# A change to a kernel

A Trainium2 kernel in raw Bass. Each change is traced through the code before it is run; then its result is given, and at the end why.

## The inputs

From the reference program:

~~~python
kernel_name = 'mk_lm_tower_d1_tok_ids1024_r4_3b4d46'
~~~

The reference program's inputs, by name, type and shape:

~~~text
x: int32 [16, 256]
L0_tok_emb: float32 [8000, 256]
L0_tok_w_o: float32 [256, 256]
L0_tok_w1: float32 [256, 1024]
L0_tok_b1: float32 [1024]
L0_tok_w2: float32 [1024, 256]
L0_tok_b2: float32 [256]
L0_tok_gamma1: float32 [256]
L0_tok_beta1: float32 [256]
L0_tok_gamma2: float32 [256]
L0_tok_beta2: float32 [256]
L0_attn_WQ: float32 [256, 256]
L0_attn_bQ: float32 [256]
L0_attn_WK: float32 [256, 256]
L0_attn_bK: float32 [256]
L0_attn_WV: float32 [256, 256]
L0_attn_bV: float32 [256]
L0_attn_WO: float32 [16, 256]
L0_attn_bO: float32 [256]
L0_ffn_Wg: float32 [256, 8]
L0_ffn_W1: float32 [8, 256, 1024]
L0_ffn_b1: float32 [8, 1024]
L0_ffn_W2: float32 [8, 1024, 256]
L0_ffn_b2: float32 [8, 256]
~~~

## The kernel

This version passes the check below. Parts that the changes do not touch are left out, as marked.

~~~python
from contextlib import ExitStack
import concourse.bass as bass
from concourse import mybir
P = 128
ALU = mybir.AluOpType
ACT = mybir.ActivationFunctionType
F32 = mybir.dt.float32
F32R = mybir.dt.float32r
BF16 = mybir.dt.bfloat16
I32 = mybir.dt.int32
AX_X = mybir.AxisListType.X
EPS = 1e-5
MASKED = -400000.0
ROW_EXTRA = 4
# ... lines 15 to 33 stand in the diff
    V, D = emb.shape
    F = w1.shape[1]
    E, _, MF = mW1.shape
    HD = WO.shape[0]
    H = D // HD
    T = S // P
    C2 = D // P
    NF = F // P
    N = B * S
    CAP = -(-N // E)
    CT = CAP // P
    G = H // 4
# ... lines 46 to 48 left out
    NR = len(RING)
# ... lines 50 to 53 left out
    with ExitStack() as ctx:
        def sb(name, shape, dt=F32):
            return ctx.enter_context(nc.sbuf_tensor(name, shape, dt))
        def sem(name):
            return ctx.enter_context(nc.semaphore(name))
        bank = [ctx.enter_context(nc.psum_tensor(f"bank{k}", [P, 512], F32))[:] for k in range(8)]
# ... lines 60 to 64 left out
        before = sb("before", [P, P], BF16)
# ... lines 66 to 73 left out
        wk_sb = sb("wk_sb", [P, C2, D])
# ... lines 75 to 80 left out
        ROWS = dict(gamma1=0, beta1=1, b2=2, gamma2=3, beta2=4, bV=5, bO=6, bQ=7, bK=8)
        rows = sb("rows", [P, len(ROWS), D])
# ... lines 83 to 93 left out
        values = {s: sb(f"values_{s}", [P, T, H, 32]) for s in ("tok", "att")}
        xq_parts = sb("xq_parts", [P, T, NB, 5, 2 * HD], F32R)
        k_parts = sb("k_parts", [P, T, NB, 4, 2 * HD], F32R)
        unsplit = sb("unsplit", [P, T, D])
        QS = {s: sb(f"QS_{s}", [P, NB, S], F32R) for s in ("tok", "att")}
        KS = {s: sb(f"KS_{s}", [P, NB, 2, S], F32R) for s in ("tok", "att")}
        blockmax = sb("blockmax", [P, 3, H])
        negmax = sb("negmax", [P, T, H])
        negmaxT = sb("negmaxT", [P, G, S], F32R)
        prob = sb("prob", [P, 2, 4, 512])
        CU = sb("CU", [P, G, S])
        recip = sb("recip", [P, T, H])
        ctxn = sb("ctxn", [P, T, H, HD])
        feats = sb("feats", [P, 4, C2, S])
        ctxnT, x1T, h1T, h2T = (feats[:, k] for k in range(4))
        hid = sb("hid", [P, NF, CAP])
        resid = sb("resid", [P, T, D])
        normed = sb("normed", [P, T, D])
# ... lines 112 to 117 stand in the diff
        NORMS = ("x1", "y", "h1", "h2")
        stats = sb("stats", [P, T, 6])
        mv = {k: sb(f"mv_{k}", [P, T, 2]) for k in NORMS}
        rstd = {k: sb(f"rstd_{k}", [P, T]) for k in NORMS}
        shift = {k: sb(f"shift_{k}", [P, T]) for k in NORMS}
        var = sb("var", [P, T])
        halved = sb("halved", [P, T], I32)
        corr = sb("corr", [P, T])
        zsum = sb("zsum", [P, T, HD])
        zT = sb("zT", [HD, S])
        h2row = sb("h2row", [P, T, ROW])
        tokid = sb("tokid", [P, T], I32)
# ... lines 130 to 152 left out
        mb2_sb, yb = scaled, unsplit
# ... lines 154 to 163 left out
        ring_filled = sem("ring_filled")
        ring_read = sem("ring_read")
# ... lines 166 to 170 left out
        ctx_turned = {s: sem(f"ctx_turned_{s}") for s in ("tok", "att")}
        ctx_normed = {s: sem(f"ctx_normed_{s}") for s in ("tok", "att")}
        turned = {s: sem(f"turned_{s}") for s in ("tok", "att")}
        stacked = {s: sem(f"stacked_{s}") for s in ("tok", "att")}
        values_ready = {s: sem(f"values_ready_{s}") for s in ("tok", "att")}
        gathered = sem("gathered")
        x_split, x_parts = sem("x_split"), sem("x_parts")
        ctxnT_turned = sem("ctxnT_turned")
        ctxnT_ready = sem("ctxnT_ready")
        attn_out = sem("attn_out")
        x_added = sem("x_added")
        x1_stats = sem("x1_stats")
        x1_normed = sem("x1_normed")
        x1_turned = sem("x1_turned")
        x1T_ready = sem("x1T_ready")
        x1b_ready = sem("x1b_ready")
        up_done = sem("up_done")
        relu_act = sem("relu_act")
# ... lines 189 to 196 stand in the diff
        h1_turned = sem("h1_turned")
        h1T_ready = sem("h1T_ready")
        h1b_ready = sem("h1b_ready")
        q_proj, k_proj, v_proj = sem("q_proj"), sem("k_proj"), sem("v_proj")
        q_ready, k_ready = sem("q_ready"), sem("k_ready")
        q_split, k_split = sem("q_split"), sem("k_split")
        q_parted, k_parted = sem("q_parted"), sem("k_parted")
        z_ready = sem("z_ready")
        z_turned = sem("z_turned")
        zT_ready = sem("zT_ready")
        z_out = sem("z_out")
        h2_ready = sem("h2_ready")
# ... lines 209 to 236 left out
        def after(eng, semaphore, value):
            if not isinstance(value, int) or value > 0:
                eng.wait_ge(semaphore, value)
        def after_apart(eng, semaphore, value):
            if not isinstance(value, int) or value > 0:
                eng.wait_ge(semaphore, value)
                eng.sem_inc(passed, 1)
        def count(i, lag, per, c):
            return i * per + (c - lag * per)
        def run_count(s, i, per, c):
            if isinstance(i, int) and i in (0, B):
                return (2 * i - (i == B)) * per + c
            return i * (2 * per) + ((-1 if s == "tok" else 0) * per + c)
        def first_run(i, per, c):
            return run_count("att" if isinstance(i, int) and i == B else "tok", i, per, c)
# ... lines 252 to 263 left out
        def _(sp):
# ... lines 265 to 271 left out
            for k, r in enumerate((gamma1, beta1, b2, gamma2, beta2, bV, bO, bQ, bK)):
                load(rows[:, k, :], r.rearrange("(a d) -> a d", a=1).to_broadcast([P, D]))
# ... lines 274 to 277 left out
            load(wk_sb[:], WK.rearrange("(c p) n -> p c n", p=P))
# ... lines 279 to 303 left out
        def _(pool):
# ... lines 305 to 339 left out
            def link(ins, i):
                ins.then_inc(pool_step, 1)
                steps[1] += 1
                after_apart(pool, pool_step, i * steps[0] + steps[1])
            def gather(i, now):
                link(pool.tensor_copy(gidx[:], idx_all[:, bass.ds(i * T, T)]), now)
# ... lines 346 to 348 left out
            def take_values(i):
                after_apart(pool, gathered, count(i, 0, T * DMA, T * DMA))
                pool.tensor_copy(values["tok"][:, :, :, 0:HD],
                                 xg[:].rearrange("p t (h d) -> p t h d", h=H)).then_inc(values_ready["tok"], 1)
            pool.wait_ge(ids_ready, 1)
            gather(0, 0)
            take_values(0)
            pool.dma_start(slots_dram.rearrange("(p s) r -> p s r", p=P),
                           empty[:].rearrange("p (a r) -> p a r", a=1).to_broadcast([P, E * CAP // P, ROW])
                           ).then_inc(scattered, DMA)
            pool.wait_ge(loaded, N_LOADS * DMA)
            pool.wait_ge(vec_const, 10)
            pool.wait_ge(scattered, DMA)
            def iteration(i, on):
                tok, att, routed = on
                at_start = steps[1]
                if tok:
                    after_apart(pool, values_ready["tok"], count(i, 0, 1, 1))
# ... lines 367 to 380 stand in the diff
                    for t in range(T):
                        ins = pool.tensor_tensor(h1b[:, t, :], h1[:, t, :], bo16[:], ALU.add)
                    ins.then_inc(h1b_ready, 1)
                if tok:
                    after_apart(pool, x_added, count(i, 0, 1, 1))
                    take_values(i + 1)
                    after_apart(pool, x1_normed, count(i, 0, 1, 1))
                    for t in range(T):
                        ins = pool.tensor_tensor(scaled[:, t, :], normed[:, t, :], rows[:, ROWS["gamma1"], :], ALU.mult)
                    link(ins, i)
                    for t in range(T):
                        ins = pool.tensor_tensor(x1b[:, t, :], scaled[:, t, :], be1b2[:], ALU.add)
                    ins.then_inc(x1b_ready, 1)
                if routed:
                    link(pool.tensor_scalar(tokid[:], tokid[:], float(S), None, ALU.add), i)
                    after_apart(pool, scattered, count(i, 2, T * DMA, DMA))
                    pool.tensor_copy(h2row[:, :, D + 1:D + 2].bitcast(I32),
                                     tokid[:].rearrange("p (t a) -> p t a", a=1)).then_inc(tokid_ready, 1)
                    after_apart(pool, slot_ready, count(i, 2, 1, 1))
                    after_apart(pool, tokid_ready, count(i, 2, 1, 1))
# ... lines 401 to 405 left out
            def pooled(i, on):
                if isinstance(i, int):
                    if i == B and steps[0]:
                        steps[0], steps[1] = 0, steps[1] + (B - 2) * STEADY_POOL
                    iteration(i, on)
                else:
                    steps[0], steps[1] = STEADY_POOL, steps[1] - 2 * STEADY_POOL
                    assert iteration(i, on) == STEADY_POOL
                    steps[1] += STEADY_POOL
            iterations(pool, pooled)
            pool.wait_ge(out_stored, B * DMA + DMA)
            with pool.Fori(0, E // 2, 1) as j:
                for k in range(2):
                    for t in range(CT):
                        after_apart(pool, e_out, j * (2 * CT) + k * CT + t + 1)
# ... lines 421 to 427 left out
        def _(act):
            def core(s, i, n):
                if n in TURNED_SLOT:
                    h = TURNED_SLOT.index(n)
                    g, r = h // 4, h % 4
                    after(act, scores, run_count(s, i, H, h + 1))
                    after(act, ctx_done, run_count(s, i, G, g - 1))
# ... lines 435 to 437 left out
                if n in VALUE_SLOT:
                    g = VALUE_SLOT.index(n)
                    after(act, ctx_done, run_count(s, i, G, g + 1))
# ... lines 441 to 456 left out
            def apply(k, dst, src):
                for t in range(T):
                    ins = act.activation(dst[:, t, :], src[:, t, :], ACT.Identity,
                                         bias=shift[k][:, t:t + 1], scale=rstd[k][:, t:t + 1])
                return ins
# ... lines 462 to 473 left out
                ins.then_inc(who, 1)
            act.wait_ge(vec_const, 10)
            act.wait_ge(x_split, 1)
            repeat(xq_parts, ((1, 4), (2, 3), (1, 0)), x_parts)
            for m in range(2 * G):
                stack("tok", 0, m, TOK_BANK[m])
            act.wait_ge(loaded, N_LOADS * DMA)
            def iteration(i, on):
                tok, att, routed = on
                for n in range(SLOTS):
                    if tok:
# ... lines 485 to 516 stand in the diff
                        after(act, x_split, count(i, 0, 1, 2))
                        repeat(xq_parts, ((1, 4), (2, 3), (1, 0)), x_parts)
# ... lines 519 to 532 stand in the diff
                                                 bias=be1c[:, c:c + 1], scale=g1c[:, c:c + 1])
                        ins.then_inc(x1T_ready, 1)
                    for pair_of in (0, 2):
                        if n == UP[pair_of][0] + 1 and tok:
                            relu(i, pair_of, UP[pair_of][1])
                    if n in TOK_TURN_SLOT and tok:
                        m = TOK_TURN_SLOT.index(n)
                        stack("tok", i + 1, m, TOK_BANK[m])
            iterations(act, iteration)
            with act.Fori(0, E // 2, 1) as j:
                for k in range(2):
                    for f in range(NF):
# ... lines 545 to 548 left out
        def _(dve):
# ... lines 550 to 556 left out
            const(dve.tensor_reduce(headmask[:, 0:1], half_rows[:], AX_X, ALU.add))
            const(dve.tensor_scalar(headmask[:, 1:2], headmask[:, 0:1], -1.0, 1.0, ALU.mult, ALU.add))
# ... lines 559 to 562 left out
            const(dve.tensor_scalar(ids_n[:], ids_f[:], 0.0, float(V), ALU.is_lt, ALU.mult))
            const(dve.tensor_tensor(ids_f[:], ids_f[:], ids_n[:], ALU.add))
# ... lines 565 to 569 left out
            const(dve.tensor_tensor(be1b2[:], rows[:, ROWS["beta1"], :], rows[:, ROWS["b2"], :], ALU.add))
            const(dve.tensor_scalar(bo16[:], rows[:, ROWS["bO"], :], float(H), None, ALU.mult))
            links = [None, 0, 0]
            def link(ins, apart=False):
                ins.then_inc(vector_step, 1)
                links[2] += 1
                (after_apart if apart else after)(dve, vector_step, links[0] * links[1] + links[2])
            def newton(k):
                link(dve.scalar_tensor_tensor(out=corr[:], in0=rstd[k][:], scalar=-0.5, in1=rstd[k][:],
                                              op0=ALU.mult, op1=ALU.mult))
                link(dve.tensor_tensor(corr[:], corr[:], var[:], ALU.mult))
                link(dve.scalar_tensor_tensor(out=rstd[k][:], in0=corr[:], scalar=1.5, in1=rstd[k][:],
                                              op0=ALU.add, op1=ALU.mult))
            def moments(k, src):
                for t in range(T):
                    ins = dve.bn_stats(stats[:, t, :], src[:, t, 0:D])
                link(ins, apart=True)
                for t in range(T):
                    ins = dve.bn_aggr(mv[k][:, t, :], stats[:, t, :])
                link(ins)
                link(dve.tensor_scalar(var[:], mv[k][:, :, 1], EPS, None, ALU.add))
                link(dve.tensor_scalar(halved[:], var[:].bitcast(I32), 1, None, ALU.logical_shift_right))
                link(dve.tensor_scalar(rstd[k][:].bitcast(I32), halved[:], -1.0, float(0x5F3759DF), ALU.mult, ALU.add))
            def deviation(k):
                for _ in range(NEWTON):
                    newton(k)
# ... lines 596 to 603 stand in the diff
                if kind == "M":
                    dve.tensor_copy(negmaxT[0:4, index, :], bank[n % 2][0:4, 0:S]).then_inc(ring_read, 1)
                    return
                h = index
                if s == "tok":
                    src, dst = bank[n % 2].rearrange("p (t k) -> p t k", t=T), blockmax[:, 0:T, h]
                else:
                    src, dst = bank[n % 2][:, 0:3 * P].rearrange("p (b k) -> p b k", b=3), blockmax[:, :, h]
                dve.tensor_reduce(dst, src, AX_X, ALU.max).then_inc(ring_read, 1)
                if h % 4 == 3:
                    after(dve, ring_read, filled)
                    heads = slice(h - 3, h + 1)
                    if s == "att":
                        link(dve.tensor_tensor(blockmax[:, 1, heads], blockmax[:, 1, heads],
                                               blockmax[:, 2, heads], ALU.max))
                    dve.tensor_scalar(negmax[:, :, heads], blockmax[:, 0:T, heads], -1.0, None,
                                      ALU.mult).then_inc(neg_ready, 1)
            def normalise_ctx(s, i, lag, banks):
                for t in range(T):
                    after(dve, ctx_turned[s], count(i, lag, T, t + 1))
                    tile = bank[banks[t]].rearrange("p (h w) -> p h w", w=32)
                    link(dve.reciprocal(recip[:, t, :], tile[:, :, HD]))
                    dve.tensor_tensor(ctxn[:, t], tile[:, :, 0:HD],
                                      recip[:, t, :].rearrange("p (h a) -> p h a", a=1).to_broadcast([P, H, HD]),
                                      ALU.mult).then_inc(ctx_normed[s], 1)
            def split(dst, src, who):
                a = 1 if dst is xq_parts else 0
                flat, src = dst[:].rearrange("p t b l w -> p (t b) l w"), src[:].rearrange("p t (b w) -> p (t b) w", b=NB)
                link(dve.tensor_copy(flat[:, :, a, :], src))
                dve.tensor_tensor(flat[:, :, a + 1, :], src, flat[:, :, a, :].bitcast(F32),
                                  ALU.subtract).then_inc(who, 1)
            def biased(k, bias):
                return (bank[k].rearrange("p (t d) -> p t d", t=T),
                        rows[:, ROWS[bias]:ROWS[bias] + 1, :].to_broadcast([P, T, D]))
            def relu(i, pair_of, k):
                after(dve, up_done, count(i, 0, NF // 2, pair_of + 1))
                for f in (2 * pair_of, 2 * pair_of + 1):
                    ins = dve.tensor_scalar(hid[:, f, 0:S], bank[k][:, (f % 2) * S:(f % 2 + 1) * S],
                                            b1_sb[:, f:f + 1], 0.0, ALU.add, ALU.max)
                ins.then_inc(relu_dve, 1)
            def spread(stat):
                return stat[:].rearrange("p (t a) -> p t a", a=1).to_broadcast([P, T, E])
            def iteration(i, on):
                tok, att, routed = on
                links[0] = i
                at_start = links[2]
                for n in range(SLOTS):
                    if tok:
                        core("tok", i, n)
                    if att:
                        core("att", i, n - ATT_SLOT)
                    if n == 2 and routed:
                        normalise_ctx("att", i, 2, (5, 6))
# ... lines 657 to 692 stand in the diff
                            ins = dve.tensor_tensor(values["att"][:, t, :, 0:HD],
# ... lines 694 to 700 stand in the diff
                        after(dve, scattered, count(i, 2, T * DMA, DMA))
                        dve.tensor_tensor(h2row[:, :, 0:D], bank[7].rearrange("p (t d) -> p t d", t=T), h1b[:],
# ... lines 703 to 720 stand in the diff
                                                    bank[5][:, t * D:(t + 1) * D].rearrange("p (h d) -> p h d", h=H),
                                                    values["tok"][:, t, :, 0:HD], ALU.add)
# ... lines 723 to 731 stand in the diff
                        after(dve, logits_read, count(i, 2, 1, 1))
                        link(dve.tensor_reduce(lmax[:], lg[:], AX_X, ALU.max))
                        dve.tensor_tensor(lsh[:], lg[:], spread(lmax), ALU.subtract).then_inc(shifted, 1)
                        link(dve.tensor_tensor(eq[:], lg[:], spread(lmax), ALU.is_equal))
                        link(dve.tensor_tensor(eqr[:], eq[:], rev[:], ALU.mult))
# ... lines 737 to 747 stand in the diff
                                               ALU.add))
                        dve.tensor_tensor(counts[:], counts[:], bank[7][:, T * E:T * E + E],
                                          ALU.add).then_inc(ranks_read, 1)
                        link(dve.tensor_tensor(sel[:], onehot[:], posr[:], ALU.mult))
                        link(dve.tensor_reduce(locf[:], sel[:], AX_X, ALU.add))
                        dve.tensor_scalar(over[:], locf[:], float(CAP), float(NOWHERE), ALU.is_ge, ALU.mult)
                        link(dve.tensor_tensor(sel[:], onehot[:], ebase[:], ALU.mult))
                        link(dve.tensor_reduce(slotf[:], sel[:], AX_X, ALU.add))
                        link(dve.tensor_tensor(slotf[:], slotf[:], locf[:], ALU.add))
                        link(dve.tensor_tensor(slotf[:], slotf[:], over[:], ALU.add))
                        dve.tensor_copy(sloti[:], slotf[:]).then_inc(slot_ready, 1)
                    for pair_of in (1, 3):
                        if n == UP[pair_of][0] + 1 and tok:
                            relu(i, pair_of, UP[pair_of][1])
# ... lines 762 to 765 left out
            def vectored(i, on):
                if isinstance(i, int):
                    if i == B:
                        links[1], links[2] = 0, links[2] + (B - 2) * STEADY_VECTOR
                    iteration(i, on)
                else:
                    links[1], links[2] = STEADY_VECTOR, links[2] - 2 * STEADY_VECTOR
                    n = iteration(i, on)
                    assert n == STEADY_VECTOR, n
                    links[2] += STEADY_VECTOR
            iterations(dve, vectored)
            with dve.Fori(0, E // 2, 1) as j:
                for k in range(2):
                    e = j * 2 + k
                    dve.wait_ge(e_loaded[k], (j + 1) * (5 * DMA))
                    for t in range(CT):
                        ins = dve.tensor_scalar(xen[:, t, :], xe[:, k, t, 0:D], xe[:, k, t, D + 2:D + 3],
                                                xe[:, k, t, D + 3:D + 4], ALU.subtract, ALU.mult)
# ... lines 784 to 788 left out
                    for t in range(CT):
                        n = j * (2 * CT) + k * CT + t + 1
                        dve.wait_ge(e_down, n)
                        dve.tensor_tensor(yb[:, t % 2, :], bank[6 + t % 2][:, 0:D], mb2_sb[:, k, :],
                                          ALU.add).then_inc(e_biased, 1)
                        dve.wait_ge(e_biased, n + 1)
                        dve.scalar_tensor_tensor(out=yo[:, k, t, :], in0=yb[:, t % 2, :], scalar=xe[:, k, t, D:D + 1],
                                                 in1=xe[:, k, t, 0:D], op0=ALU.mult, op1=ALU.add).then_inc(e_out, 1)
        @block.tensor
        def _(pe):
# ... lines 799 to 804 left out
            def project(k, srcT, w, who):
                for t in range(T):
                    for c in range(C2):
                        ins = pe.matmul(bank[k][:, t * D:(t + 1) * D], srcT[:, c, t * P:(t + 1) * P], w[:, c, :],
                                        start=(c == 0), stop=(c == C2 - 1))
                ins.then_inc(who, 1)
# ... lines 811 to 814 left out
                    ins.then_inc(who, 1)
            def turn_parts(s, i, m, k, left):
                if left:
                    after(pe, stacked[s], count(i, 0, 2 * G, left))
                parts = xq_parts if s == "tok" or m % 2 else k_parts
                for b in range(2):
                    block_of = 2 * (m // 2) + b
                    for t in range(T):
                        first_place = 1 if parts is xq_parts and m % 2 == 0 else 0
                        src = parts[:, t, block_of, first_place:first_place + 4, :].rearrange("p l w -> p (l w)")
                        ins = pe.transpose(bank[k][:, b * S + t * P:b * S + (t + 1) * P].bitcast(F32R), src, identr[:])
                ins.then_inc(turned[s], 1)
# ... lines 827 to 836 stand in the diff
                        for t in range(T):
                            col, keys = (t * P, (t + 1) * P) if causal else (t * S, S)
                            ins = pe.matmul(tile[:, col:col + keys], QS[s][:, h // 2, t * P:(t + 1) * P],
                                            KS[s][:, h // 2, h % 2, 0:keys], start=True, stop=not causal)
                            if causal:
                                d = col + t * P
                                ins = pe.matmul(tile[:, d:d + P], identb[:], maskq[:], start=False, stop=True)
                    else:
                        after(pe, neg_ready, run_count(s, i, G, index + 1))
                        for t in range(T):
                            ins = pe.transpose(tile[0:4, t * P:(t + 1) * P], negmax[:, t, 4 * index:4 * index + 4],
                                               ident[:])
                    ins.then_inc(ring_filled, 1)
                if n in TURNED_SLOT:
                    h = TURNED_SLOT.index(n)
                    g, r = h // 4, h % 4
                    tile = bank[2 + h % 2]
                    after(pe, ring_read, run_count(s, i, NR, RING.index(("M", g)) + 1))
                    after(pe, probs, run_count(s, i, H, h - 1))
# ... lines 856 to 867 left out
                if n in VALUE_SLOT:
                    g = VALUE_SLOT.index(n)
                    after(pe, values_ready[s], count(seq, 0, 1, 1))
                    after(pe, probs, run_count(s, i, H, 4 * g + 4))
                    after(pe, ctx_copied, run_count(s, i, G, g))
# ... lines 873 to 887 left out
            def iteration(i, on):
                tok, att, routed = on
                for n in range(SLOTS):
                    if tok:
                        core("tok", i, n)
                    if att:
                        core("att", i, n - ATT_SLOT)
                    if n == 0 and att:
                        after(pe, stacked["tok"], 2 * G * (B + 1) if not tok else count(i, 0, 2 * G, 2 * G))
                    if n in DOWN_SLOT and att:
                        t, half = divmod(DOWN_SLOT.index(n), 2)
                        if t and routed:
                            after(pe, ctx_normed["att"], count(i, 2, T, 1))
                        for f in range(half * NF // 2, (half + 1) * NF // 2):
                            if t == 0:
                                after(pe, relu_dve if f // 2 % 2 else relu_act, count(i, 1, 2, f // 4 + 1))
                            ins = pe.matmul(bank[(7, 5)[t]][:, 0:D], hid[:, f, t * P:(t + 1) * P], w2_sb[:, f, :],
                                            start=(f == 0), stop=(f == NF - 1))
                        if half:
                            ins.then_inc(down_done, 1)
# ... lines 908 to 924 stand in the diff
                        if m == 0:
                            after(pe, k_parted, count(i, 1, 1, 1))
                        if m == 1:
                            after(pe, q_parted, count(i, 1, 1, 1))
# ... lines 929 to 942 stand in the diff
                            after(pe, ranks_read, count(i, 3, 1, 1))
                        after(pe, zT_ready, count(i, 2, 1, 1))
                        for t in range(T):
                            ins = pe.matmul(bank[7][:, t * D:(t + 1) * D], zT[:, t * P:(t + 1) * P], wo_sb[:],
                                            start=True, stop=True)
                        ins.then_inc(z_out, 1)
                    if n == 28 and tok:
                        after(pe, ctx_copied, run_count("tok", i, G, G))
                        if att:
                            after(pe, stacked["att"], count(i, 1, 2 * G, 2 * G))
# ... lines 953 to 970 stand in the diff
                        for t in range(T):
                            for c in range(C2):
                                ins = pe.matmul(bank[5][:, t * E:(t + 1) * E], h2T[:, c, t * P:(t + 1) * P],
                                                wg_sb[:, c, :], start=(c == 0), stop=(c == C2 - 1))
                        ins.then_inc(logits, 1)
                    if n in TOK_TURN_SLOT and tok:
                        m = TOK_TURN_SLOT.index(n)
                        if m == 0:
                            after(pe, x_parts, count(i, 0, 1, 2))
                        if m == 3 and routed:
                            after(pe, ranks_read, count(i, 2, 1, 1))
                        if m == 5:
                            after(pe, relu_act, count(i, 0, 2, 2))
# ... lines 984 to 990 stand in the diff
                        turn(5, normed, x1_turned)
                    for pair_of, (slot, k) in enumerate(UP):
                        if n == slot and tok:
                            if pair_of == 0:
                                after(pe, x1T_ready, count(i, 0, 1, 1))
                                after(pe, stacked["tok"], count(i, 0, 2 * G, 2 * G + 2))
                            if pair_of == 2:
                                after(pe, relu_act, count(i, 0, 2, 1))
                            if pair_of == 3:
                                after(pe, relu_dve, count(i, 0, 2, 1))
                            for f in (2 * pair_of, 2 * pair_of + 1):
                                for c in range(C2):
                                    ins = pe.matmul(bank[k][:, (f % 2) * S:(f % 2 + 1) * S],
# ... lines 1004 to 1010 stand in the diff
                        pe.matmul(bank[7][:, 0:E], before[:], onehotb[:, 0, :], start=True, stop=True)
                        pe.matmul(bank[7][:, E:2 * E], before[:], onehotb[:, 1, :], start=True, stop=False)
                        pe.matmul(bank[7][:, E:2 * E], onesb[:], onehotb[:, 0, :], start=False, stop=True)
                        pe.matmul(bank[7][:, 2 * E:3 * E], onesb[:], onehotb[:, 0, :], start=True, stop=False)
                        pe.matmul(bank[7][:, 2 * E:3 * E], onesb[:], onehotb[:, 1, :], start=False, stop=True
                                  ).then_inc(ranked, 1)
            iterations(pe, iteration)
            with pe.Fori(0, E // 2, 1) as j:
                for k in range(2):
                    e = j * 2 + k
                    pe.wait_ge(e_normed, e + 1)
# ... lines 1022 to 1048 left out
def kernel(**inputs):
# ... lines 1050 to 1055 left out
    for name in _INS:
        a = _np.ascontiguousarray(inputs[name])
        arrays[f"in_{name}_dram"] = a
        args.append(nc.dram_tensor(f"in_{name}_dram", a.shape, _mybir.dt.from_np(a.dtype), kind="ExternalInput").ap())
    for i, (shape, dtype) in enumerate(_OUTS):
        dt = _mybir.dt.from_np(_np.dtype(dtype))
        args.append(nc.dram_tensor(f"out_{i}_dram", shape, dt, kind="ExternalOutput").ap())
# ... lines 1063 to 1065 left out
~~~

## The check

Each version is built for the chip and then run in the instruction-level simulator with its race detector on. The run must end, and the outputs must be finite and agree with the reference within bounds. A version can fail by a data race, a semaphore race, a deadlock, NaN or inf, wrong values, a read of memory that it has not written, or a refusal by the build. The simulator fills memory that was never written with NaN and refuses most reads of bytes that still belong to an earlier tile.

## Change 1, to the kernel above

~~~diff
--- before.py
+++ after.py
@@ -15,19 +15,20 @@
 DMA = 16
 NEWTON = 3
 SLOTS = 48
-ATT_SLOT = 20
+ATT_SLOT = 21
 RING = [("S", 0), ("S", 1), ("S", 2), ("S", 3), ("S", 4), ("S", 5), ("M", 0), ("S", 6), ("S", 7), ("S", 8), ("S", 9),
         ("M", 1), ("S", 10), ("S", 11), ("S", 12), ("S", 13), ("M", 2), ("S", 14), ("S", 15), ("M", 3)]
+RING_SLOT = [*range(19), 20]
 TURNED_SLOT = [7, 8, 9, 10, 12, 13, 14, 15, 17, 18, 19, 20, 21, 22, 23, 24]
-VALUE_SLOT = [11, 16, 21, 26]
+VALUE_SLOT = [12, 17, 22, 26]
 ATT_BANK, ATT_LEFT = [7, 5, 6, 7, 5, 6, 7, 5], [0, 0, 0, 1, 2, 3, 4, 5]
 TOK_BANK, TOK_LEFT = [7, 6, 7, 7, 7, 6, 7, 5], [0, 0, 1, 3, 4, 2, 5, 0]
-ATT_TURN_SLOT = [17, 18, 19, 20, 21, 22, 23, 24]
-TOK_TURN_SLOT = [33, 35, 37, 41, 43, 45, 46, 47]
-DOWN_SLOT = [0, 1, 3, 4]
-UP = [(38, 6), (40, 5), (42, 6), (44, 5)]
-STEADY_VECTOR = 80
-STEADY_POOL = 4
+ATT_TURN_SLOT = [16, 17, 18, 19, 20, 21, 22, 23]
+TOK_TURN_SLOT = [33, 35, 37, 42, 44, 45, 46, 47]
+DOWN_SLOT = [0, 1, 4, 5]
+UP = [(39, 6), (41, 5), (43, 6), (45, 5)]
+STEADY_VECTOR = 82
+STEADY_POOL = 3
 def lm_tower_kernel(nc, x, emb, w_o, w1, b1, w2, b2, gamma1, beta1, gamma2, beta2,
                     WQ, bQ, WK, bK, WV, bV, WO, bO, Wg, mW1, mb1, mW2, mb2, out):
     B, S = x.shape
@@ -112,6 +113,7 @@
         normed_h1 = sb("normed_h1", [P, T, D])
         normed_h2 = sb("normed_h2", [P, T, D])
         scaled = sb("scaled", [P, T, D])
+        scaled_y = unsplit
         x1b = sb("x1b", [P, T, D])
         h1 = sb("h1", [P, T, D])
         h1b = sb("h1b", [P, T, D])
@@ -189,8 +191,6 @@
         relu_dve = sem("relu_dve")
         down_done = sem("down_done")
         y_added = sem("y_added")
-        y_stats = sem("y_stats")
-        y_normed = sem("y_normed")
         h1_ready = sem("h1_ready")
         h1_stats = sem("h1_stats")
         h1_normed = sem("h1_normed")
@@ -367,14 +367,6 @@
                     after_apart(pool, x_split, count(i, 0, 1, 1))
                     gather(i + 1, i)
                 if att:
-                    after_apart(pool, x1b_ready, count(i, 1, 1, 1))
-                    after_apart(pool, y_normed, count(i, 1, 1, 1))
-                    for t in range(T):
-                        ins = pool.tensor_tensor(scaled[:, t, :], normed[:, t, :], rows[:, ROWS["gamma2"], :], ALU.mult)
-                    link(ins, i)
-                    for t in range(T):
-                        ins = pool.tensor_tensor(h1[:, t, :], scaled[:, t, :], rows[:, ROWS["beta2"], :], ALU.add)
-                    ins.then_inc(h1_ready, 1)
                     if routed:
                         after_apart(pool, h2_ready, count(i, 2, 1, 1))
                     after_apart(pool, h1_ready, count(i, 1, 1, 1))
@@ -485,32 +477,28 @@
                         core("tok", i, n)
                     if att:
                         core("att", i, n - ATT_SLOT)
-                    if n == 7 and att:
-                        after(act, y_stats, count(i, 1, 1, 1))
-                        after(act, x1b_ready, count(i, 1, 1, 1))
-                        apply("y", normed, resid).then_inc(y_normed, 1)
-                    if n == 12 and att:
+                    if n == 11 and att:
                         after(act, h1_stats, count(i, 1, 1, 1))
                         apply("h1", normed_h1, h1).then_inc(h1_normed, 1)
-                    if n == 13 and att:
+                    if n == 12 and att:
                         after(act, h1_turned, count(i, 1, 1, 1))
                         leave(h1T, 6).then_inc(h1T_ready, 1)
-                    if n == 15 and att:
+                    if n == 14 and att:
                         after(act, q_split, count(i, 1, 1, 1))
                         repeat(xq_parts, ((1, 0), (2, 3)), q_parted)
-                    if n == 16 and att:
+                    if n == 15 and att:
                         after(act, k_split, count(i, 1, 1, 1))
                         repeat(k_parts, ((1, 2), (0, 3)), k_parted)
                     if n in ATT_TURN_SLOT and att:
                         m = ATT_TURN_SLOT.index(n)
                         stack("att", i - 1, m, ATT_BANK[m])
-                    if n == 26 and routed:
+                    if n == 24 and routed:
                         after(act, z_turned, count(i, 2, 1, 1))
                         act.activation(zT[:], bank[6][0:HD, 0:S], ACT.Copy).then_inc(zT_ready, 1)
-                    if n == 30 and tok:
+                    if n == 31 and tok:
                         after(act, ctxnT_turned, count(i, 0, 1, 1))
                         leave(ctxnT, 7).then_inc(ctxnT_ready, 1)
-                    if n == 31 and routed:
+                    if n == 28 and routed:
                         after(act, h2_stats, count(i, 2, 1, 1))
                         apply("h2", normed_h2, h2row[:, :, 0:D]).then_inc(h2_normed, 1)
                     if n == 32 and tok:
@@ -519,14 +507,14 @@
                     if n == 32 and routed:
                         after(act, h2_turned, count(i, 2, 1, 1))
                         leave(h2T, 6).then_inc(h2T_ready, 1)
-                    if n == 34 and tok:
+                    if n == 35 and tok:
                         after(act, x1_stats, count(i, 0, 1, 1))
-                        after(act, h1_ready, i)
+                        after(act, x1b_ready, i)
                         apply("x1", normed, resid).then_inc(x1_normed, 1)
-                    if n == 36 and routed:
+                    if n == 37 and routed:
                         after(act, shifted, count(i, 2, 1, 1))
                         act.activation(lexp[:], lsh[:], ACT.Exp).then_inc(exped, 1)
-                    if n == 36 and tok:
+                    if n == 37 and tok:
                         after(act, x1_turned, count(i, 0, 1, 1))
                         for c in range(C2):
                             ins = act.activation(x1T[:, c, :], bank[5][:, c * S:(c + 1) * S], ACT.Identity,
@@ -596,8 +584,9 @@
                 return dve.scalar_tensor_tensor(out=shift[k][:], in0=mv[k][:, :, 0], scalar=-1.0, in1=rstd[k][:],
                                                 op0=ALU.mult, op1=ALU.mult)
             def core(s, i, n):
-                if not 0 <= n < NR:
+                if n not in RING_SLOT:
                     return
+                n = RING_SLOT.index(n)
                 kind, index = RING[n]
                 filled = run_count(s, i, NR, n + 1)
                 after(dve, ring_filled, filled)
@@ -657,36 +646,51 @@
                         after(dve, ctx_normed["att"], count(i, 2, T, T))
                         dve.tensor_reduce(zsum[:], ctxn[:].rearrange("p t h d -> p t d h"), AX_X,
                                           ALU.add).then_inc(z_ready, 1)
-                    if n == 5 and att:
+                    if n in (3, 6) and att:
+                        t = n // 6
+                        after(dve, down_done, count(i, 1, T, t + 1))
+                        if t == 0:
+                            after(dve, x1b_ready, count(i, 1, 1, 1))
+                        dve.tensor_tensor(resid[:, t, :], bank[(7, 5)[t]][:, 0:D], x1b[:, t, :], ALU.add
+                                          ).then_inc(y_added, 1)
+                        if t == T - 1:
+                            after(dve, y_added, count(i, 1, T, T))
+                            moments("y", resid)
+                    if n == 7 and att:
+                        link(deviation("y"))
+                    if n == 8 and att:
+                        if routed:
+                            after(dve, h1b_ready, count(i, 2, 1, 1))
+                            after(dve, h1_normed, count(i, 2, 1, 1))
                         for t in range(T):
-                            after(dve, down_done, count(i, 1, T, t + 1))
-                            if t == 0:
-                                after(dve, x1b_ready, count(i, 1, 1, 1))
-                            dve.tensor_tensor(resid[:, t, :], bank[(7, 5)[t]][:, 0:D], x1b[:, t, :], ALU.add
-                                              ).then_inc(y_added, 1)
-                        after(dve, y_added, count(i, 1, T, T))
-                        moments("y", resid)
-                    if n == 6 and att:
-                        deviation("y").then_inc(y_stats, 1)
-                    if n == 10 and att:
+                            ins = dve.scalar_tensor_tensor(out=scaled_y[:, t, :], in0=resid[:, t, :],
+                                                           scalar=mv["y"][:, t, 0:1], in1=rows[:, ROWS["gamma2"], :],
+                                                           op0=ALU.subtract, op1=ALU.mult)
+                        link(ins)
+                        for t in range(T):
+                            ins = dve.scalar_tensor_tensor(out=h1[:, t, :], in0=scaled_y[:, t, :],
+                                                           scalar=rstd["y"][:, t:t + 1], in1=rows[:, ROWS["beta2"], :],
+                                                           op0=ALU.mult, op1=ALU.add)
+                        ins.then_inc(h1_ready, 1)
+                    if n == 9 and att:
                         after(dve, h1_ready, count(i, 1, 1, 1))
                         moments("h1", h1)
-                    if n == 11 and att:
+                    if n == 10 and att:
                         deviation("h1").then_inc(h1_stats, 1)
-                    if n == 14 and att:
+                    if n == 13 and att:
                         after(dve, q_proj, count(i, 1, 1, 1))
                         after(dve, turned["tok"], count(i, 0, 2 * G, 2 * G))
                         dve.tensor_tensor(unsplit[:], *biased(7, "bQ"), ALU.add).then_inc(q_ready, 1)
                         after(dve, q_ready, count(i, 1, 1, 1))
                         split(xq_parts, unsplit, q_split)
-                    if n == 15 and att:
+                    if n == 14 and att:
                         after(dve, k_proj, count(i, 1, 1, 1))
                         after(dve, q_split, count(i, 1, 1, 1))
                         after(dve, turned["att"], count(i, 1, 2 * G, 0))
                         dve.tensor_tensor(unsplit[:], *biased(5, "bK"), ALU.add).then_inc(k_ready, 1)
                         after(dve, k_ready, count(i, 1, 1, 1))
                         split(k_parts, unsplit, k_split)
-                    if n == 16 and att:
+                    if n == 15 and att:
                         after(dve, v_proj, count(i, 1, 1, 1))
                         after(dve, ctx_done, first_run(i, G, 0))
                         for t in range(T):
@@ -694,7 +698,7 @@
                                                     bank[6][:, t * D:(t + 1) * D].rearrange("p (h d) -> p h d", h=H),
                                                     rows[:, ROWS["bV"], :].rearrange("p (h d) -> p h d", h=H), ALU.add)
                         ins.then_inc(values_ready["att"], 1)
-                    if n == 28 and routed:
+                    if n == 26 and routed:
                         after(dve, z_out, count(i, 2, 1, 1))
                         after(dve, h1b_ready, count(i, 2, 1, 1))
                         after(dve, out_stored, count(i, 2, DMA, DMA))
@@ -703,18 +707,18 @@
                                           ALU.add).then_inc(h2_ready, 1)
                         after(dve, h2_ready, count(i, 2, 1, 1))
                         moments("h2", h2row)
-                    if n == 29 and tok:
-                        normalise_ctx("tok", i, 0, (5, 6))
-                    if n == 30 and routed:
+                    if n == 27 and routed:
                         deviation("h2").then_inc(h2_stats, 1)
                         dve.tensor_copy(h2row[:, :, D + 2], mv["h2"][:, :, 0])
                         dve.tensor_copy(h2row[:, :, D + 3], rstd["h2"][:])
+                    if n == 29 and tok:
+                        normalise_ctx("tok", i, 0, (5, 6))
                     if n == 31 and tok:
                         after(dve, gathered, count(i, 0, T * DMA, 2 * T * DMA))
                         if att:
                             after(dve, turned["att"], count(i, 1, 2 * G, 2 * G))
                         split(xq_parts, xg, x_split)
-                    if n == 32 and tok:
+                    if n == 33 and tok:
                         after(dve, attn_out, count(i, 0, 1, 1))
                         for t in range(T):
                             ins = dve.tensor_tensor(resid[:, t, :].rearrange("p (h d) -> p h d", h=H),
@@ -723,9 +727,9 @@
                         ins.then_inc(x_added, 1)
                         after(dve, x_added, count(i, 0, 1, 1))
                         moments("x1", resid)
-                    if n == 33 and tok:
+                    if n == 34 and tok:
                         deviation("x1").then_inc(x1_stats, 1)
-                    if n == 35 and routed:
+                    if n == 36 and routed:
                         after(dve, logits, count(i, 2, 1, 1))
                         dve.tensor_copy(lg[:], bank[5][:, 0:T * E].rearrange("p (t e) -> p t e", t=T)
                                         ).then_inc(logits_read, 1)
@@ -737,11 +741,11 @@
                         link(dve.tensor_reduce(first[:], eqr[:], AX_X, ALU.max))
                         link(dve.tensor_tensor(onehot[:], eqr[:], spread(first), ALU.is_equal))
                         dve.tensor_copy(onehotb[:], onehot[:]).then_inc(onehot_ready, 1)
-                    if n == 37 and routed:
+                    if n == 38 and routed:
                         after(dve, exped, count(i, 2, 1, 1))
                         link(dve.tensor_reduce(lsum[:], lexp[:], AX_X, ALU.add))
                         dve.reciprocal(h2row[:, :, D], lsum[:])
-                    if n == 40 and routed:
+                    if n == 41 and routed:
                         after(dve, ranked, count(i, 2, 1, 1))
                         link(dve.tensor_tensor(posr[:], bank[7][:, 0:T * E].rearrange("p (t e) -> p t e", t=T),
                                                counts[:].rearrange("p (a e) -> p a e", a=1).to_broadcast([P, T, E]),
@@ -827,10 +831,11 @@
             def core(s, i, n):
                 causal = s == "att"
                 seq = i - 1 if causal else i
-                if 0 <= n < NR:
-                    kind, index = RING[n]
-                    tile = bank[n % 2]
-                    after(pe, ring_read, run_count(s, i, NR, n - 1))
+                if n in RING_SLOT:
+                    place = RING_SLOT.index(n)
+                    kind, index = RING[place]
+                    tile = bank[place % 2]
+                    after(pe, ring_read, run_count(s, i, NR, place - 1))
                     if kind == "S":
                         h = index
                         after(pe, stacked[s], count(seq, 0, 2 * G, 2 * (h // 4) + 2))
@@ -908,17 +913,17 @@
                     if n == 1 and routed:
                         after(pe, ctx_copied, run_count("att", i - 1, G, G))
                         turn_ctx("att", (5, 6), ctx_turned["att"])
-                    if n == 13 and att:
+                    if n == 12 and att:
                         if routed:
                             after(pe, ctx_normed["att"], count(i, 2, T, T))
                         after(pe, h1_normed, count(i, 1, 1, 1))
                         turn(6, normed_h1, h1_turned)
-                    if n == 14 and att:
+                    if n == 13 and att:
                         after(pe, h1T_ready, count(i, 1, 1, 1))
                         project(7, h1T, wq_sb, q_proj)
+                    if n == 14 and att:
+                        project(5, h1T, wk_sb, k_proj)
                     if n == 15 and att:
-                        project(5, h1T, wk_sb, k_proj)
-                    if n == 16 and att:
                         project(6, h1T, wv_sb, v_proj)
                     if n in ATT_TURN_SLOT and att:
                         m = ATT_TURN_SLOT.index(n)
@@ -929,14 +934,14 @@
                         if m == 2:
                             after(pe, values_ready["att"], count(i, 1, 1, 1))
                         turn_parts("att", i - 1, m, ATT_BANK[m], ATT_LEFT[m])
-                    if n == 25 and routed:
+                    if n == 24 and routed:
                         if att:
                             after(pe, stacked["att"], count(i, 1, 2 * G, 6))
                         after(pe, z_ready, count(i, 2, 1, 1))
                         for t in range(T):
                             ins = pe.transpose(bank[6][0:HD, t * P:(t + 1) * P], zsum[:, t, :], ident[:])
                         ins.then_inc(z_turned, 1)
-                    if n == 27 and routed:
+                    if n == 25 and routed:
                         if att:
                             after(pe, stacked["att"], count(i, 1, 2 * G, 7))
                         else:
@@ -953,18 +958,18 @@
                         else:
                             after(pe, stacked["tok"], count(i, 0, 2 * G, 2 * G))
                         turn_ctx("tok", (5, 6), ctx_turned["tok"])
-                    if n == 30 and tok:
+                    if n == 31 and tok:
                         after(pe, ctx_normed["tok"], count(i, 0, T, T))
                         if routed:
                             after(pe, h2_ready, count(i, 2, 1, 1))
                         turn(7, ctxn[:].rearrange("p t h d -> p t (h d)"), ctxnT_turned)
-                    if n == 31 and tok:
+                    if n == 32 and tok:
                         after(pe, ctxnT_ready, count(i, 0, 1, 1))
                         project(5, ctxnT, w_o_sb, attn_out)
-                    if n == 32 and routed:
+                    if n == 31 and routed:
                         after(pe, h2_normed, count(i, 2, 1, 1))
                         turn(6, normed_h2, h2_turned)
-                    if n == 34 and routed:
+                    if n == 35 and routed:
                         after(pe, h2T_ready, count(i, 2, 1, 1))
                         if tok:
                             after(pe, x_added, count(i, 0, 1, 1))
@@ -984,7 +989,7 @@
                         if m == 7:
                             after(pe, relu_dve, count(i, 0, 2, 2))
                         turn_parts("tok", i + 1, m, TOK_BANK[m], TOK_LEFT[m])
-                    if n == 36 and tok:
+                    if n == 37 and tok:
                         if routed:
                             after(pe, logits_read, count(i, 2, 1, 1))
                         after(pe, x1_normed, count(i, 0, 1, 1))
@@ -1004,7 +1009,7 @@
                                                     w1_sb[:, c, f * P:(f + 1) * P], x1T[:, c, :],
                                                     start=(c == 0), stop=(c == C2 - 1))
                             ins.then_inc(up_done, 1)
-                    if n == 39 and routed:
+                    if n == 40 and routed:
                         after(pe, onehot_ready, count(i, 2, 1, 1))
                         if tok:
                             after(pe, stacked["tok"], count(i, 0, 2 * G, 2 * G + 3))
~~~

### Trace

1. The diff, hunk by hunk.
- Constants: `ATT_SLOT` 20→21; new `RING_SLOT` (places 0..18 at slots 0..18, place 19 at slot 20); new VALUE, turn, DOWN and UP slots; `STEADY_VECTOR` 82, `STEADY_POOL` 3.
- `scaled_y = unsplit`; semaphores `y_stats`, `y_normed` removed.
- Pool loses the y scale and shift that wrote `scaled` and `h1`.
- ACT loses `apply("y")`; slots move; `apply("x1")` waits on `x1b_ready` instead of `h1_ready`.
- DVE: ring remap; y add split over slots 3 and 6; `h1` computed at slot 8; other slots move.
- PE: ring remap; slots move over banks 5, 6, 7.

2. Link counts. Vector: `link(deviation("y"))` and `link(ins)` after `scaled_y` add two, so 80+2=82. Pool: one `link(ins, i)` leaves, so 4-1=3. Both agree with the constants that the iteration asserts.

3. Does the removed Pool block take needed waits with it? It waited on `x1b_ready` and `y_normed`. Remaining Pool writer of `scaled` is the x1 block, behind `x1_normed`. For trip i that comes from ACT after `after(act, x1b_ready, i)`, i.e. after Pool's last read of `scaled` in trip i-1. At i=0 the wait is skipped and nothing came before. `normed` itself: Pool's old read ends before `x1b_ready` = i, and PE's read ended before ACT's own wait on `x1_turned` at slot 37. Both orders are explicit.

4. The DVE y chain. With bank[7] viewed as T×D=512 columns and two DOWN banks, T=2; `t = n // 6` gives 0 at 3 and 1 at 6. PE runs t=0 at slots 0, 1 into bank 7 and t=1 at 4, 5 into bank 5. DVE waits `down_done` for t+1. Trip 1: values 1 and 2; trip 2: 3 and 4. At slot 6 `y_added` reaches T before `moments`. `resid` was last read by ACT's x1 apply, and `x1b_ready` at count i follows `x1_normed`.

5. Operands of the new instructions: `mv["y"][:, t, 0:1]` and `rstd["y"][:, t:t + 1]` are [P,1] fp32, which the Trainium skill allows as per-partition scalars on VectorE. All tensors are 128-partition SBUF. The page warns that a same-engine read after write can be stale without a semaphore. `mv` is linked in `moments`, `rstd` by the last `newton` link, `scaled_y` by `link(ins)` before the second loop. The result (y-mean)·gamma2·rstd+beta2 equals the old normalisation.

6. Can `h1` be overwritten while read? Readers are Pool's `h1b` add and ACT's h1 apply. For routed trips, DVE waits `h1b_ready` and `h1_normed` at `count(i, 2, 1, 1)` = i-1. In trip 2 that is 1, the sequence written in trip 1. Trip 1 is not routed and has no earlier h1. Its own `bn_stats` was passed by a link wait. Ordered.

7. Does `scaled_y` collide with `unsplit`? At slot 13 the Q write follows DVE's own `h1_ready` wait at slot 9, after the last `scaled_y` read. In the other direction, the K split's last read raises `k_split`; ACT's repeat, `k_parted`, PE's turns and DVE's `turned["att"]` wait at slot 31 follow before the next trip's slot 8. The last att trip has no successor in the loop. The name is safe both ways.

8. Could Pool and DVE block each other? In trip i Pool waits `h2_ready` = i-1 (DVE slot 26), then `h1_ready` = i (slot 8), and raises `h1b_ready` = i. DVE slots 8 and 26 need only i-1, from Pool's previous trip. No cycle arises.

9. Ring remap. Tok places sit at slots 0..18 and 20; att at 21..39 and 41. PE and DVE both use the place for bank and count, so fills run tok 19 then att 0 on both. M3 at slot 20 needs `neg_ready` 4 from S15 at slot 18; head 12 turns at slot 21. Att head 0 turns at 28 after M0 at 27. The last VALUE lands at 26+21=47, still below 48.

10. VALUE moved to 12, 17, 22. Head 8 at slot 17 waits `ctx_done` 1, raised at PE slot 12; head 12 at 21 waits 2, raised at 17 once `probs` reaches 8, all heads done earlier. No wait points forward. Att rewrites CU from slot 33, behind the tok context turn at PE slot 28.

11. Banks in slots 12–25. h1 turn: bank 6 at 12, read by ACT before `h1T_ready`; Q bank 7 at 13, K bank 5 at 14, V bank 6 at 15. The y reads of banks 7 and 5 precede `h1_normed`. Att turn m=0 (slot 16) waits `k_parted`, after Q's bank 7 read and K's bank 5 read; m=2 waits `values_ready["att"]`. z at 24 (bank 6) waits stacked 6, covering m=5; z_out at 25 (bank 7) waits 7, covering m=6, and `zT_ready` from ACT slot 24. These waits separate the pairs named.

12. Banks in slots 28–47. Slot 31: ctxnT in bank 7 waits `h2_ready`; h2 in bank 6 follows the `ctx_normed["tok"]` wait in the same slot. Slot 32 waits `ctxnT_ready`, freeing bank 7 for m=0 at 33. Logits at 35 wait `h2T_ready`, printed before the turn block, so m=1 at 35 finds bank 6 free. The x1 turn at 37 waits `logits_read` and `x1_normed`. Pair 0 at 39 waits stacked 2G+2; ranks at 40 wait 2G+3; m=3 at 42 waits `ranks_read`, DVE slot 41. m=5 at 45 waits `relu_act` 2 from ACT slot 44 (pair 2 at PE 43). m=7 at 47 waits `relu_dve` 2 from DVE 46 (pair 3 at PE 45). Each producer sits earlier.

13. Cross-engine order of the moved work: DVE h2 26, 27 → ACT 28 → PE 31 → ACT 32 → PE 35 → DVE 36 → ACT 37 → DVE 38. Likewise DVE 29 → PE 31 → ACT 31 → PE 32 → DVE 33, 34 → ACT 35 → PE 37 → ACT 37 → PE 39. Within slot 37 ACT's exp needs only DVE 36. Nothing loops back.

14. Lines left out (parts of `core`, `stack`, the expert loop) cannot be traced; no printed line points to a fault there. The riskiest access is the DVE write of `h1` at slot 8; `after(dve, h1b_ready, count(i, 2, 1, 1))` with its `h1_normed` twin closes it. No race, cycle or wrong value was found, so the version is expected to pass.

Verdict before the run: it passes the check (chance of passing: 85 in 100).

### Result

The version passed the check.

## Why change 1 passed

A near version failed with a data race:

~~~text
PsumBankConflict: PSUM bank conflict (core 0): PE WRITE(bank1) and the earlier DVE READ(bank1) both use PSUM bank 1, partitions 0-31, and nothing orders them: the earlier instruction is DVE instruction #139 and engine PE is only synchronized with DVE instructions through #138.
Prior Instruction I-1554 : DVE TensorCopy wait:S[ring_filled]>=40 out=[dt.float32r@negmaxT_set+768:[[1024, 4], [1, 256]]] in=[dt.float32@bank1_set:[[512, 4], [1, 256]]]  update:S[ring_read]++1
[cut]
~~~

From that version to this one:

~~~diff
--- before.py
+++ after.py
@@ -16,5 +16,5 @@
 NEWTON = 3
 SLOTS = 48
-ATT_SLOT = 19
+ATT_SLOT = 21
 RING = [("S", 0), ("S", 1), ("S", 2), ("S", 3), ("S", 4), ("S", 5), ("M", 0), ("S", 6), ("S", 7), ("S", 8), ("S", 9),
         ("M", 1), ("S", 10), ("S", 11), ("S", 12), ("S", 13), ("M", 2), ("S", 14), ("S", 15), ("M", 3)]
~~~

The easiest place to break was the shared ring in banks 0 and 1. Code rule: tok and att share one running count of `ring_filled` and `ring_read`, and PE's reuse wait, `after(pe, ring_read, run_count(s, i, NR, place - 1))`, is right only if all 20 tok places come before att place 0.

`RING_SLOT = [*range(19), 20]` puts tok's last place, ("M", 3), at slot 20. With `ATT_SLOT = 21`, att place 0 comes at 21. In trip 1, M3 is fill 40 and read 40, and att place 1, also in bank 1, waits for `ring_read` 40, so that read orders it.

The near version's only difference is `ATT_SLOT = 19`. Att place 0 then comes at slot 19, before M3. In DVE order its read is the 40th and M3's the 41st. PE's att place 1 still waits for 40, which att place 0's read meets. The message fits: the unordered read is the TensorCopy with `wait:S[ring_filled]>=40` into `negmaxT_set+768`, which is M3, and PE is synchronised only through the DVE instruction before it. The message names PE's write only by its bank; att place 1 is the likely writer.

The Trainium skill (PSUM — Partial Sum Buffer) states that two engines on one bank and quadrant at the same time collide, and that the hardware does not arbitrate.

The trace in hindsight. The forecast was right. Step 9 decided it: "fills run tok 19 then att 0 on both" is the very order that the near version loses, with tok at 0..18 and 20 and att at 21..39 and 41, recounted. Step 9 and most of step 10 use the printed parts of `core`; step 14 names the parts left out (`core`, `stack`, expert loop) as untraced. The pass settles for the simulator the bank reuse in steps 11 and 12, the `h1` overwrite in step 6 and the `unsplit` sharing in step 7; behaviour on a chip was not run.

To carry over. When a change opens a gap in one stream's slots on a ring shared with another stream under one running semaphore count, recheck that the first stream's last place still precedes the second's first, since the reuse waits count on that order.
